# A change to a kernel

A Trainium2 kernel in raw Bass for eight cores. Each change is traced through the code before it is run; then its result is given, and at the end why.

## The inputs

From the reference program:

~~~python
kernel_name = 'mk_recurrent_d1_jaxref_2048_3093e5'
def setup_inputs(seed: int = 0):
    np.random.seed(seed)
    _w = jnp.asarray
    def _L0_attn_setup():
        import jax, jax.numpy as jnp
        import numpy as np
        D_MODEL = 2048
        N_STATE = 256
        RANK = 64
        LEVELS = int(np.log2(N_STATE))
        B, S = (4, 4096)
        def _apply_butterfly(state, A_factors):
            b, s, n = state.shape
            x = state.reshape((b, s) + (2,) * LEVELS)
            for lvl in range(LEVELS):
                ax = 2 + lvl
                x = jnp.moveaxis(jnp.tensordot(x, A_factors[lvl], axes=[[ax], [0]]), -1, ax)
            return x.reshape(b, s, n)
        key = jax.random.key(seed)
        ks = jax.random.split(key, 7)
        u = jax.random.normal(ks[0], (B, S, D_MODEL), dtype=jnp.float32)
        A_factors = jax.random.normal(ks[1], (LEVELS, 2, 2), dtype=jnp.float32)
        A_factors = A_factors / jnp.linalg.norm(A_factors, axis=-1, keepdims=True)
        W_b_rank = jax.random.normal(ks[2], (D_MODEL, RANK), dtype=jnp.float32) * (1.0 / np.sqrt(D_MODEL))
        W_b_state = jax.random.normal(ks[3], (RANK, N_STATE), dtype=jnp.float32) * (1.0 / np.sqrt(RANK))
        W_c_rank = jax.random.normal(ks[4], (N_STATE, RANK), dtype=jnp.float32) * (1.0 / np.sqrt(N_STATE))
        W_c_model = jax.random.normal(ks[5], (RANK, D_MODEL), dtype=jnp.float32) * (1.0 / np.sqrt(RANK))
        D_vec = jax.random.normal(ks[6], (D_MODEL,), dtype=jnp.float32) * 0.02
        return {'u': u, 'A_factors': A_factors, 'W_b_rank': W_b_rank, 'W_b_state': W_b_state, 'W_c_rank': W_c_rank, 'W_c_model': W_c_model, 'D_vec': D_vec}
    _L0_attn_in = _L0_attn_setup()
    def _L0_ffn_setup():
        import jax, jax.numpy as jnp
        import numpy as np
        QMAX = 127.0
        QMIN = -128.0
        key = jax.random.key(seed)
        k1, k2, k3 = jax.random.split(key, 3)
        B, N, D, O = (4, 4096, 2048, 2048)
        x = jax.random.normal(k1, (B, N, D), dtype=jnp.float32)
        weight = jax.random.normal(k2, (O, D), dtype=jnp.float32)
        bias = jax.random.normal(k3, (O,), dtype=jnp.float32)
        return {'x': x, 'weight': weight, 'bias': bias}
    _L0_ffn_in = _L0_ffn_setup()
    _d = {
        "L0_attn_u": _L0_attn_in["u"],
        "L0_attn_A_factors": _L0_attn_in["A_factors"],
        "L0_attn_W_b_rank": _L0_attn_in["W_b_rank"],
        "L0_attn_W_b_state": _L0_attn_in["W_b_state"],
        "L0_attn_W_c_rank": _L0_attn_in["W_c_rank"],
        "L0_attn_W_c_model": _L0_attn_in["W_c_model"],
        "L0_attn_D_vec": _L0_attn_in["D_vec"],
        "L0_ffn_weight": _L0_ffn_in["weight"],
        "L0_ffn_bias": _L0_ffn_in["bias"],
    }
    _x0 = _d["L0_attn_u"]
    _d["L0_attn_u"] = jax.random.normal(jax.random.fold_in(jax.random.key(seed), 1), (8, 4096, 2048), dtype=_x0.dtype)
    del _x0
    return _d
~~~

## The kernel

This version passes the check below.

~~~python
import numpy as np
import concourse.bass as bass
import concourse.mybir as mybir
from concourse.bass_utils import run_bass_kernel_spmd
from contextlib import ExitStack
F32 = mybir.dt.float32
F16 = mybir.dt.float16
ALU = mybir.AluOpType
AX = mybir.AxisListType
ACT = mybir.ActivationFunctionType
C = 32
NT = 16
D = 2048
EPS = 1e-5
M32 = float(1.5 * 2.0 ** 23)
M16 = 1536.0
NU = 6
NX = 4
SR = 8
NS = 4
NM, VS, QM, PW, RP, XS, A2 = 0, 1, 2, 3, 5, 7, 8
def ring(i, n):
    return 16 * (i // n + 1)
def build():
    nc = bass.Bass("TRN2", target_bir_lowering=False,
                   detect_race_conditions=False)
    u_h = nc.dram_tensor("u", [C * 128, D], F32, kind="ExternalInput").ap()
    A_h = nc.dram_tensor("A", [8, 2, 2], F32, kind="ExternalInput").ap()
    wbr_h = nc.dram_tensor("Wbr", [D, 64], F32, kind="ExternalInput").ap()
    wbs_h = nc.dram_tensor("Wbs", [64, 256], F32, kind="ExternalInput").ap()
    wcr_h = nc.dram_tensor("Wcr", [256, 64], F32, kind="ExternalInput").ap()
    wcm_h = nc.dram_tensor("Wcm", [64, D], F32, kind="ExternalInput").ap()
    dv_h = nc.dram_tensor("Dv", [D], F32, kind="ExternalInput").ap()
    wff_h = nc.dram_tensor("Wff", [D, D], F32, kind="ExternalInput").ap()
    bias_h = nc.dram_tensor("bias", [D], F32, kind="ExternalInput").ap()
    out_h = nc.dram_tensor("out", [C * 128, D], F32, kind="ExternalOutput").ap()
    with ExitStack() as es:
        sb = lambda n, s, dt=F32: es.enter_context(nc.sbuf_tensor(n, s, dt))
        pes = ExitStack()
        stg = [pes.enter_context(nc.sbuf_tensor(f"stg{i}", [128, D], F32)) for i in range(NS)]
        wq = pes.enter_context(nc.sbuf_tensor("wq", [128, 2, D], F16))
        pes.close()
        y16 = sb("y16", [128, 2, D], F16)
        zs = sb("zs", [128, 2, D], F16)
        xn = sb("xn", [128, 2, D], F16)
        uB5 = sb("ub5", [128, D])
        uB4 = sb("ub4", [128, D])
        ub = [sb(f"ub{i}", [128, D]) for i in range(4)] + [uB4, uB5]
        wT = sb("wT", [128, NT, D], F16)
        drep = sb("drep", [128, D], F16)
        brep = sb("brep", [128, D], F16)
        q32 = sb("q32", [128, D])
        v16 = sb("v16", [128, 2, D], F16)
        xT = sb("xT", [128, NX, NT, 128], F16)
        wbr16 = sb("wbr16", [128, NT, 64], F16)
        wcm16 = sb("wcm16", [128, D], F16)
        z2sb = sb("z2sb", [128, 2, 128], F16)
        stats = sb("stats", [128, SR, 16])
        wstat = sb("wstat", [128, NT, 4])
        exn = sb("exn", [128, 2])
        cst = sb("cst", [128, 1])
        ones32 = sb("ones32", [128, 128])
        ones16 = sb("ones16", [1, 128], F16)
        ident = sb("ident", [128, 128])
        ident16 = sb("ident16", [128, 128], F16)
        abuf = sb("abuf", [1, 32])
        arep = sb("arep", [64, 32])
        wbsA = sb("wbsA", [64, 256])
        wbsB = sb("wbsB", [64, 256])
        wbsT = sb("wbsT", [128, 2, 64])
        wcrS = sb("wcrS", [128, 2, 64])
        wsmT = sb("wsmT", [64, 128])
        wbrS = sb("wbrS", [128, NT, 64])
        ffnps = es.enter_context(nc.psum_tensor("ffnps", [128, D], F32))
        pps = ExitStack()
        tps = pps.enter_context(nc.psum_tensor("tps", [128, 2, NT, 128], F16))
        pps.close()
        zps = es.enter_context(nc.psum_tensor("zps", [128, D], F32))
        sem = lambda n: es.enter_context(nc.semaphore(n))
        ab_ld = sem("ab_ld")
        sm_ld = sem("sm_ld")
        wbr_ld = sem("wbr_ld")
        wcm_ld = sem("wcm_ld")
        row_ld = sem("row_ld")
        w_ld = [sem(f"w_ld{i}") for i in range(NS)]
        u_ld = [sem(f"u_ld{i}") for i in range(NU)]
        x_tr = [sem(f"x_tr{i}") for i in range(NX)]
        o_st = [sem(f"o_st{i}") for i in range(NU)]
        o_last = sem("o_last")
        d_cst = sem("d_cst")
        d_bf = sem("d_bf")
        d_ws = sem("d_ws")
        d_wd = sem("d_wd")
        d_we = sem("d_we")
        d_qm = sem("d_qm")
        d_pw = sem("d_pw")
        d_sc = sem("d_sc")
        d_v = sem("d_v")
        d_rnd = sem("d_rnd")
        d_t = sem("d_t")
        d_s = sem("d_s")
        d_y = sem("d_y")
        d_sg = sem("d_sg")
        d_out = sem("d_out")
        a_pre = sem("a_pre")
        a_wbr = sem("a_wbr")
        a_wq = sem("a_wq")
        a_we = sem("a_we")
        a_sum = sem("a_sum")
        a_sq = sem("a_sq")
        a_xn = sem("a_xn")
        a_z2 = sem("a_z2")
        a_zs = sem("a_zs")
        a_silu = sem("a_silu")
        p_pre = sem("p_pre")
        p_wt = sem("p_wt")
        p_z2 = sem("p_z2")
        p_z3 = sem("p_z3")
        p_ffn = sem("p_ffn")
        g_iota = sem("g_iota")
        g_pow = sem("g_pow")
        block = es.enter_context(nc.Block())
        st = lambda c, k, n=1: stats[:, c % SR, k:k + n]
        L = C - 1
        PARTS = [(0, 1024), (1024, 1536), (1536, 2048)]
        ycount = lambda c, h: 2 * c + h + 1 if c >= 2 else 2 * h + c + 1
        ybank = lambda c, h: h if c >= 2 else c
        zcount = lambda c, h: 4 * (c // 2) + 2 * h + c % 2 + 1
        @block.sync
        def _(sync):
            def uload(c):
                if c >= NU:
                    sync.wait_ge(o_st[c % NU], ring(c - NU, NU))
                sync.dma_start(out=ub[c % NU][:],
                               in_=u_h[c * 128:(c + 1) * 128, :]).then_inc(u_ld[c % NU], 16)
            def transpose(c):
                sync.wait_ge(d_v, c + 1)
                if c >= NX:
                    sync.wait_ge(p_ffn, ycount(c - NX, 1))
                sync.dma_start_transpose(out=xT[:, c % NX, :, :],
                                         in_=v16[:, c % 2, :]).then_inc(x_tr[c % NX], 16)
            sync.wait_ge(w_ld[0], 16)
            uload(0)
            uload(1)
            sync.dma_start(out=ub[3][0:64, :], in_=wcm_h).then_inc(wcm_ld, 16)
            uload(2)
            transpose(0)
            transpose(1)
            sync.wait_ge(a_pre, 6)
            uload(3)
            sync.wait_ge(a_wq, NT)
            sync.wait_ge(p_wt, NT)
            uload(4)
            transpose(2)
            transpose(3)
            uload(5)
            transpose(4)
            uload(6)
            transpose(5)
            uload(7)
            for a in range(4, C - 2, 2):
                if a + 4 < C:
                    uload(a + 4)
                transpose(a + 2)
                transpose(a + 3)
                if a + 5 < C:
                    uload(a + 5)
            for k, (lo, hi) in enumerate(PARTS):
                sync.wait_ge(d_out, L + k + 1)
                sync.dma_start(out=out_h[L * 128:C * 128, lo:hi],
                               in_=ub[L % NU][:, lo:hi]).then_inc(o_last, 16)
            for i in range(NU - 1):
                sync.wait_ge(o_st[(L - NU + 1 + i) % NU], ring(L - NU + 1 + i, NU))
            sync.wait_ge(o_last, 48)
        @block.scalar
        def _(scalar):
            scalar.preload_act_table(ACT.Silu)
            scalar.dma_start(out=abuf[:], in_=A_h.rearrange("a b c -> (a b c)").rearrange(
                "(a b) -> a b", a=1)).then_inc(ab_ld, 16)
            scalar.dma_start(out=wbsA[:], in_=wbs_h).then_inc(sm_ld, 16)
            scalar.dma_start(out=wcrS[:], in_=wcr_h.rearrange("(j p) n -> p j n", p=128)
                             ).then_inc(sm_ld, 16)
            scalar.dma_start(out=wbrS[:], in_=wbr_h.rearrange("(t p) n -> p t n", p=128)
                             ).then_inc(wbr_ld, 16)
            def evict(done, dst, src):
                scalar.wait_ge(p_pre, done)
                scalar.activation(out=dst, in_=src, func=ACT.Identity).then_inc(a_pre, 1)
            def quant(oc):
                scalar.wait_ge(d_ws, 3 * oc + 3)
                if oc >= 2:
                    scalar.wait_ge(p_wt, oc - 1)
                scalar.activation(out=wq[:, oc % 2, :], in_=stg[oc % NS][:], func=ACT.Identity,
                                  scale=wstat[:, oc, 2:3], bias=cst[:, 0:1]).then_inc(a_wq, 1)
            def wevict(oc):
                scalar.wait_ge(p_wt, oc + 1)
                scalar.activation(out=wT[:, 8:16, oc * 128:(oc + 1) * 128],
                                  in_=tps[:, oc % 2, 8:16, :],
                                  func=ACT.Identity).then_inc(a_we, 1)
            def msum(c):
                scalar.wait_ge(u_ld[c % NU], ring(c, NU))
                if c >= 1:
                    scalar.wait_ge(d_qm, c)
                if c >= SR:
                    scalar.wait_ge(d_y, 2 * (c - SR) + 2)
                scalar.activation(out=q32[:], in_=ub[c % NU][:], func=ACT.Identity,
                                  scale=-1.0 / D, accum_out=st(c, NM)).then_inc(a_sum, 1)
            def msquare(c):
                scalar.wait_ge(a_sum, c + 1)
                scalar.activation(out=q32[:], in_=ub[c % NU][:], func=ACT.Square,
                                  bias=st(c, NM), accum_out=st(c, VS)).then_inc(a_sq, 1)
            def moments(c):
                msum(c)
                msquare(c)
            def xnorm(c):
                scalar.wait_ge(d_v, c + 1)
                if c >= 2:
                    scalar.wait_ge(d_s, c - 1)
                scalar.activation(out=xn[:, c % 2, :], in_=v16[:, c % 2, :], func=ACT.Identity,
                                  scale=st(c, XS)).then_inc(a_xn, 1)
            def z2evict(p):
                scalar.wait_ge(p_z2, 2 * p + 2)
                if p >= 2:
                    scalar.wait_ge(p_z3, 4 * (p - 2) + 4)
                scalar.activation(out=z2sb[:, p % 2, :], in_=zps[:, 0:128] if p else ffnps[:, 1024:1152],
                                  func=ACT.Identity).then_inc(a_z2, 1)
            def zevict(c, h):
                if c >= 2:
                    scalar.wait_ge(d_out, c - 1)
                scalar.wait_ge(p_z3, zcount(c, h))
                scalar.activation(out=zs[:, c % 2, h * 1024:(h + 1) * 1024],
                                  in_=zps[:, (c % 2) * 1024:(c % 2 + 1) * 1024], func=ACT.Identity,
                                  scale=st(c, XS)).then_inc(a_zs, 1)
            def silu(c):
                scalar.wait_ge(d_y, ycount(c, 1))
                scalar.activation(out=y16[:, c % 2, :], in_=y16[:, c % 2, :],
                                  func=ACT.Silu).then_inc(a_silu, 1)
            evict(1, arep[:], ffnps[0:64, 0:32])
            evict(2, drep[:], zps[:])
            evict(3, brep[:], ffnps[:])
            evict(4, wbsT[:], ffnps[:, 0:128].rearrange("p (a b) -> p a b", a=2))
            evict(5, wsmT[:], ffnps[0:64, 512:640])
            scalar.wait_ge(d_cst, 7)
            SUM = {2: 0, 4: 1, 8: 2, 11: 3}
            for oc in range(NT):
                if oc in SUM:
                    msum(SUM[oc])
                if oc - 1 in SUM:
                    msquare(SUM[oc - 1])
                quant(oc)
                if oc >= 1:
                    wevict(oc - 1)
                if oc == 5:
                    evict(6, wcm16[:], ffnps[:])
                if oc == 7:
                    scalar.wait_ge(wbr_ld, 16)
                    scalar.activation(out=wbr16[:], in_=wbrS[:], func=ACT.Identity).then_inc(a_wbr, 1)
                if oc == 10:
                    z2evict(0)
            wevict(NT - 1)
            xnorm(0)
            xnorm(1)
            zevict(0, 0)
            zevict(1, 0)
            moments(4)
            zevict(0, 1)
            zevict(1, 1)
            silu(0)
            z2evict(1)
            xnorm(2)
            moments(5)
            silu(1)
            xnorm(3)
            for a in range(2, C, 2):
                zevict(a, 0)
                if a > 2:
                    silu(a - 1)
                if a > 2 and a + 3 < C:
                    moments(a + 3)
                zevict(a + 1, 0)
                if a > 2 and a + 4 < C:
                    moments(a + 4)
                zevict(a, 1)
                silu(a)
                zevict(a + 1, 1)
                if a == 2:
                    moments(a + 4)
                if a + 2 < C:
                    xnorm(a + 2)
                    z2evict(a // 2 + 1)
                    xnorm(a + 3)
            for k, (lo, hi) in enumerate(PARTS):
                scalar.wait_ge(d_y, 2 * L + k + 1)
                scalar.activation(out=y16[:, L % 2, lo:hi], in_=y16[:, L % 2, lo:hi],
                                  func=ACT.Silu).then_inc(a_silu, 1)
        @block.vector
        def _(vector):
            vector.memset(exn[:], -0.5).then_inc(d_cst, 1)
            vector.memset(ones32[:], 1.0).then_inc(d_cst, 1)
            vector.memset(ones16[:], 1.0).then_inc(d_cst, 1)
            vector.memset(cst[:, 0:1], M16).then_inc(d_cst, 1)
            vector.wait_ge(g_iota, 1)
            vector.tensor_single_scalar(out=ident[:], in_=ident[:], scalar=0.0,
                                        op=ALU.is_equal).then_inc(d_cst, 1)
            vector.wait_ge(d_cst, 5)
            vector.tensor_copy(out=ident16[:], in_=ident[:]).then_inc(d_cst, 1)
            vector.engine_nop().then_inc(d_cst, 1)
            vector.wait_ge(a_pre, 1)
            vector.wait_ge(sm_ld, 32)
            cur, nxt = wbsA, wbsB
            for lvl in range(8):
                s = 2 ** (7 - lvl)
                vsrc = cur.ap().rearrange("p (nb two s) -> p nb two s", two=2, s=s)
                vdst = nxt.ap().rearrange("p (nb two s) -> p nb two s", two=2, s=s)
                for j in range(2):
                    vector.tensor_scalar(out=vdst[:, :, j, :], in0=vsrc[:, :, 1, :],
                                         scalar1=arep[:, 4 * lvl + 2 + j:4 * lvl + 3 + j],
                                         scalar2=None, op0=ALU.mult).then_inc(d_bf, 1)
                for j in range(2):
                    vector.wait_ge(d_bf, 4 * lvl + 1 + j)
                    vector.scalar_tensor_tensor(out=vdst[:, :, j, :], in0=vsrc[:, :, 0, :],
                                                scalar=arep[:, 4 * lvl + j:4 * lvl + j + 1],
                                                in1=vdst[:, :, j, :], op0=ALU.mult,
                                                op1=ALU.add).then_inc(d_bf, 1)
                vector.wait_ge(d_bf, 4 * lvl + 4)
                cur, nxt = nxt, cur
            def wscale(oc):
                vector.wait_ge(w_ld[oc % NS], ring(oc, NS))
                vector.reduce_max(out=wstat[:, oc, 0:1], in_=stg[oc % NS][:], axis=AX.X,
                                  apply_absolute_value=True).then_inc(d_ws, 1)
                vector.wait_ge(d_ws, 3 * oc + 1)
                vector.tensor_scalar(out=wstat[:, oc, 1:2], in0=wstat[:, oc, 0:1], scalar1=1e-8,
                                     scalar2=1.0 / 127.0, op0=ALU.max,
                                     op1=ALU.mult).then_inc(d_ws, 1)
                vector.wait_ge(d_ws, 3 * oc + 2)
                vector.reciprocal(out=wstat[:, oc, 2:3], in_=wstat[:, oc, 1:2]).then_inc(d_ws, 1)
            def wback(oc):
                vector.wait_ge(a_wq, oc + 1)
                vector.tensor_scalar(out=wq[:, oc % 2, :], in0=wq[:, oc % 2, :], scalar1=M16,
                                     scalar2=wstat[:, oc, 1:2], op0=ALU.subtract,
                                     op1=ALU.mult).then_inc(d_wd, 1)
            def wevict(oc):
                vector.wait_ge(p_wt, oc + 1)
                vector.tensor_copy(out=wT[:, 0:8, oc * 128:(oc + 1) * 128],
                                   in_=tps[:, oc % 2, 0:8, :]).then_inc(d_we, 1)
            def rowmax(c):
                vector.wait_ge(a_sq, c + 1)
                vector.reduce_max(out=st(c, QM), in_=q32[:], axis=AX.X).then_inc(d_qm, 1)
                vector.tensor_scalar(out=st(c, PW), in0=st(c, VS), scalar1=127.0 * 127.0 / D,
                                     scalar2=127.0 * 127.0 * EPS, op0=ALU.mult,
                                     op1=ALU.add).then_inc(d_pw, 1)
                vector.wait_ge(d_qm, c + 1)
                vector.wait_ge(d_pw, 2 * c + 1)
                vector.scalar_tensor_tensor(out=st(c, PW + 1), in0=st(c, PW), scalar=1e-24,
                                            in1=st(c, QM), op0=ALU.mult,
                                            op1=ALU.max).then_inc(d_pw, 1)
            def scaled(c):
                vector.wait_ge(g_pow, c + 1)
                vector.tensor_scalar(out=st(c, XS), in0=st(c, PW + 1), scalar1=st(c, RP + 1),
                                     scalar2=st(c, RP), op0=ALU.mult,
                                     op1=ALU.mult).then_inc(d_sc, 1)
                vector.tensor_scalar(out=st(c, A2), in0=st(c, RP + 1), scalar1=127.0,
                                     scalar2=None, op0=ALU.mult).then_inc(d_sc, 1)
                if c >= 2:
                    vector.wait_ge(x_tr[(c - 2) % NX], ring(c - 2, NX))
                    vector.wait_ge(a_xn, c - 1)
                vector.wait_ge(d_sc, 2 * c + 2)
                vector.tensor_scalar(out=v16[:, c % 2, :], in0=ub[c % NU][:], scalar1=st(c, NM),
                                     scalar2=st(c, A2), op0=ALU.add,
                                     op1=ALU.mult).then_inc(d_v, 1)
            def rnd(c):
                vector.wait_ge(p_z2, 2 * (c // 2) + 2)
                sl = xT[:, c % NX, :, :].rearrange("p a b -> p (a b)")
                vector.tensor_scalar(out=sl, in0=sl, scalar1=M32, scalar2=M32, op0=ALU.add,
                                     op1=ALU.subtract).then_inc(d_rnd, 1)
            def yhalf(c, h):
                b = ybank(c, h)
                vector.wait_ge(p_ffn, ycount(c, h))
                if c == 0:
                    vector.wait_ge(a_wq, NT)
                vector.scalar_tensor_tensor(out=y16[:, c % 2, h * 1024:(h + 1) * 1024],
                                            in0=ffnps[:, b * 1024:(b + 1) * 1024],
                                            scalar=st(c, XS),
                                            in1=brep[:, h * 1024:(h + 1) * 1024],
                                            op0=ALU.mult, op1=ALU.add).then_inc(d_y, 1)
            def dterm(c):
                vector.wait_ge(a_xn, c + 1)
                vector.tensor_mul(out=xn[:, c % 2, :], in0=xn[:, c % 2, :],
                                  in1=drep[:]).then_inc(d_t, 1)
            def ssum(c):
                vector.wait_ge(d_t, c + 1)
                vector.wait_ge(a_zs, zcount(c, 1))
                vector.tensor_add(out=zs[:, c % 2, :], in0=zs[:, c % 2, :],
                                  in1=xn[:, c % 2, :]).then_inc(d_s, 1)
            def gate(c):
                vector.wait_ge(a_silu, c + 1)
                vector.wait_ge(d_s, c + 1)
                vector.tensor_mul(out=zs[:, c % 2, :], in0=zs[:, c % 2, :],
                                  in1=y16[:, c % 2, :]).then_inc(d_sg, 1)
                vector.wait_ge(d_sg, c + 1)
                vector.tensor_add(out=ub[c % NU][:], in0=zs[:, c % 2, :],
                                  in1=ub[c % NU][:]).then_inc(d_out, 1)
            for oc in range(NT):
                wscale(oc)
                if oc >= 1:
                    wback(oc - 1)
                if oc >= 2:
                    wevict(oc - 2)
                if oc == 4:
                    rowmax(0)
                if oc == 5:
                    scaled(0)
                if oc == 6:
                    rowmax(1)
                if oc == 7:
                    scaled(1)
                if oc == 10:
                    rowmax(2)
                if oc == 11:
                    rnd(0)
                    rnd(1)
            wback(NT - 1)
            yhalf(0, 0)
            wevict(NT - 2)
            wevict(NT - 1)
            rowmax(3)
            scaled(2)
            yhalf(1, 0)
            scaled(3)
            dterm(0)
            dterm(1)
            yhalf(0, 1)
            rowmax(4)
            ssum(0)
            ssum(1)
            rnd(2)
            rnd(3)
            scaled(4)
            yhalf(1, 1)
            gate(0)
            rowmax(5)
            gate(1)
            scaled(5)
            for a in range(2, C, 2):
                b = a + 1
                if a > 2:
                    yhalf(a - 1, 1)
                    if a + 2 < C:
                        scaled(a + 2)
                    gate(a - 1)
                yhalf(a, 0)
                if a > 2 and b + 2 < C:
                    rowmax(b + 2)
                dterm(a)
                if a > 2 and b + 2 < C:
                    scaled(b + 2)
                yhalf(a, 1)
                ssum(a)
                dterm(b)
                gate(a)
                yhalf(b, 0)
                if a + 2 < C:
                    rnd(a + 2)
                    rnd(b + 2)
                ssum(b)
                if a + 4 < C:
                    rowmax(a + 4)
            for k, (lo, hi) in enumerate(PARTS):
                if k >= 1:
                    vector.wait_ge(p_ffn, 2 * L + k + 1)
                    vector.scalar_tensor_tensor(out=y16[:, L % 2, lo:hi], in0=ffnps[:, lo:hi],
                                                scalar=st(L, XS), in1=brep[:, lo:hi],
                                                op0=ALU.mult, op1=ALU.add).then_inc(d_y, 1)
                vector.wait_ge(a_silu, L + k + 1)
                vector.wait_ge(d_s, C)
                vector.tensor_mul(out=zs[:, L % 2, lo:hi], in0=zs[:, L % 2, lo:hi],
                                  in1=y16[:, L % 2, lo:hi]).then_inc(d_sg, 1)
                vector.wait_ge(d_sg, L + k + 1)
                vector.tensor_add(out=ub[L % NU][:, lo:hi], in0=zs[:, L % 2, lo:hi],
                                  in1=ub[L % NU][:, lo:hi]).then_inc(d_out, 1)
        @block.tensor
        def _(tensor):
            tensor.wait_ge(ab_ld, 16)
            tensor.wait_ge(d_cst, 7)
            tensor.matmul(ffnps[0:64, 0:32], ones32[0:1, 0:64], abuf[:],
                          start=True, stop=True).then_inc(p_pre, 1)
            tensor.wait_ge(row_ld, 32)
            for og in range(4):
                mm = tensor.matmul(zps[:, og * 512:(og + 1) * 512], ones16[:],
                                   drep[0:1, og * 512:(og + 1) * 512], start=True, stop=True)
                if og == 3:
                    mm.then_inc(p_pre, 1)
            tensor.wait_ge(a_pre, 1)
            for og in range(4):
                mm = tensor.matmul(ffnps[:, og * 512:(og + 1) * 512], ones16[:],
                                   brep[0:1, og * 512:(og + 1) * 512], start=True, stop=True)
                if og == 3:
                    mm.then_inc(p_pre, 1)
            tensor.wait_ge(d_bf, 32)
            tensor.wait_ge(a_pre, 3)
            tensor.transpose(ffnps[0:128, 0:64], wbsA[:, 0:128], ident[0:64, 0:64])
            tensor.transpose(ffnps[0:128, 64:128], wbsA[:, 128:256],
                             ident[0:64, 0:64]).then_inc(p_pre, 1)
            tensor.wait_ge(a_pre, 4)
            for k in range(2):
                col = 512 + 64 * k
                tensor.matmul(ffnps[0:64, col:col + 64], wcrS[:, 0, :], wbsT[:, 0, :],
                              start=True, stop=False)
                mm = tensor.matmul(ffnps[0:64, col:col + 64], wcrS[:, 1, :], wbsT[:, 1, :],
                                   start=False, stop=True)
                if k == 1:
                    mm.then_inc(p_pre, 1)
            def wtile(oc):
                tensor.wait_ge(d_wd, oc + 1)
                if oc >= 2:
                    tensor.wait_ge(d_we, oc - 1)
                    tensor.wait_ge(a_we, oc - 1)
                for t in range(NT):
                    mm = tensor.transpose(tps[:, oc % 2, t, :], wq[:, oc % 2, t * 128:(t + 1) * 128],
                                          ident16[:])
                    if t == NT - 1:
                        mm.then_inc(p_wt, 1)
            def z2(p):
                for c in (2 * p, 2 * p + 1):
                    tensor.wait_ge(x_tr[c % NX], ring(c, NX))
                if p >= 1:
                    tensor.wait_ge(a_zs, 4 * (p - 1) + 4)
                for t in range(NT):
                    for k in range(2):
                        h = 64 * k
                        mm = tensor.matmul(zps[h:h + 64, 0:128] if p else ffnps[h:h + 64, 1024:1152],
                                           wbr16[:, t, :], xT[:, (2 * p + k) % NX, t, :],
                                           start=(t == 0), stop=(t == NT - 1))
                        if t == NT - 1:
                            mm.then_inc(p_z2, 1)
            def z3(p, h):
                if h == 0:
                    tensor.wait_ge(a_z2, p + 1)
                    if p >= 1:
                        tensor.wait_ge(a_zs, 4 * (p - 1) + 4)
                else:
                    tensor.wait_ge(a_zs, 4 * p + 2)
                for j in range(2):
                    og = 2 * h + j
                    for k in range(2):
                        r = 64 * k
                        mm = tensor.matmul(zps[:, (2 * k + j) * 512:(2 * k + j + 1) * 512],
                                           z2sb[r:r + 64, p % 2, :],
                                           wcm16[r:r + 64, og * 512:(og + 1) * 512],
                                           start=True, stop=True)
                        if j == 1:
                            mm.then_inc(p_z3, 1)
            def ffn(c, h, t0=0, t1=NT):
                if t0 == 0:
                    tensor.wait_ge(d_rnd, c + 1)
                    if c >= 2:
                        tensor.wait_ge(d_y, ycount(c - 1, h) if c >= 3 else h + 3)
                    elif h == 1:
                        tensor.wait_ge(d_y, c + 1)
                b = ybank(c, h)
                for t in range(t0, t1):
                    for k in range(2):
                        mm = tensor.matmul(ffnps[:, (2 * b + k) * 512:(2 * b + k + 1) * 512],
                                           xT[:, c % NX, t, :],
                                           wT[:, t, (2 * h + k) * 512:(2 * h + k + 1) * 512],
                                           start=(t == 0), stop=(t == NT - 1))
                        if t == NT - 1 and k == 1:
                            mm.then_inc(p_ffn, 1)
            wtile(0)
            wtile(1)
            wtile(2)
            tensor.wait_ge(a_pre, 5)
            tensor.wait_ge(wcm_ld, 16)
            for og in range(4):
                mm = tensor.matmul(ffnps[:, og * 512:(og + 1) * 512], wsmT[:],
                                   ub[3][0:64, og * 512:(og + 1) * 512], start=True, stop=True)
                if og == 3:
                    mm.then_inc(p_pre, 1)
            for oc in range(3, 10):
                wtile(oc)
            tensor.wait_ge(a_wbr, 1)
            tensor.wait_ge(a_pre, 6)
            z2(0)
            wtile(10)
            tensor.wait_ge(d_we, 8)
            tensor.wait_ge(a_we, 8)
            ffn(0, 0, 0, 5)
            wtile(11)
            ffn(0, 0, 5, 11)
            wtile(12)
            ffn(0, 0, 11, 16)
            wtile(13)
            tensor.wait_ge(a_z2, 1)
            ffn(1, 0, 0, 5)
            wtile(14)
            ffn(1, 0, 5, 10)
            wtile(15)
            ffn(1, 0, 10, 16)
            tensor.wait_ge(d_we, NT)
            tensor.wait_ge(a_we, NT)
            z3(0, 0)
            ffn(0, 1)
            z3(0, 1)
            ffn(1, 1, 0, 8)
            z2(1)
            ffn(1, 1, 8, 16)
            for p in range(1, C // 2):
                a, b = 2 * p, 2 * p + 1
                z3(p, 0)
                ffn(a, 0)
                ffn(a, 1)
                z3(p, 1)
                ffn(b, 0)
                if b + 1 < C:
                    z2(p + 1)
                    ffn(b, 1)
            tensor.wait_ge(d_y, 2 * (L - 1) + 2)
            for og in (2, 3):
                for t in range(NT):
                    mm = tensor.matmul(ffnps[:, og * 512:(og + 1) * 512], xT[:, L % NX, t, :],
                                       wT[:, t, og * 512:(og + 1) * 512],
                                       start=(t == 0), stop=(t == NT - 1))
                    if t == NT - 1:
                        mm.then_inc(p_ffn, 1)
        @block.gpsimd
        def _(gpsimd):
            gpsimd.iota(ident[:], pattern=[[1, 128]], base=0, channel_multiplier=-1,
                        allow_small_or_imprecise_dtypes=True).then_inc(g_iota, 1)
            def wload(oc):
                if oc >= NS:
                    gpsimd.wait_ge(a_wq, oc - NS + 1)
                gpsimd.dma_start(out=stg[oc % NS][:],
                                 in_=wff_h[oc * 128:(oc + 1) * 128, :]).then_inc(w_ld[oc % NS], 16)
            gpsimd.dma_start(out=drep[0:1, :], in_=dv_h.rearrange("(a b) -> a b", a=1)
                             ).then_inc(row_ld, 16)
            gpsimd.dma_start(out=brep[0:1, :], in_=bias_h.rearrange("(a b) -> a b", a=1)
                             ).then_inc(row_ld, 16)
            gpsimd.wait_ge(sm_ld, 32)
            wload(0)
            wload(1)
            wload(2)
            wload(3)
            def power(c):
                gpsimd.wait_ge(d_pw, 2 * c + 2)
                gpsimd.tensor_tensor(out=st(c, RP, 2), in0=st(c, PW, 2), in1=exn[:],
                                     op=ALU.pow).then_inc(g_pow, 1)
            def store(c):
                gpsimd.wait_ge(d_out, c + 1)
                gpsimd.dma_start(out=out_h[c * 128:(c + 1) * 128, :],
                                 in_=ub[c % NU][:]).then_inc(o_st[c % NU], 16)
            gpsimd.wait_ge(d_cst, 7)
            for oc in range(NS, NT):
                wload(oc)
                if oc == 7:
                    power(0)
                if oc == 9:
                    power(1)
                if oc == 14:
                    power(2)
            power(3)
            power(4)
            store(0)
            power(5)
            for a in range(2, C, 2):
                store(a - 1)
                if a > 2 and a + 3 < C:
                    power(a + 3)
                store(a)
                if a + 4 < C:
                    power(a + 4)
    return nc
_CACHED = None
def _get_nc():
    global _CACHED
    if _CACHED is None:
        _CACHED = build()
    return _CACHED
def kernel(L0_attn_u, L0_attn_A_factors, L0_attn_W_b_rank, L0_attn_W_b_state,
           L0_attn_W_c_rank, L0_attn_W_c_model, L0_attn_D_vec, L0_ffn_weight,
           L0_ffn_bias):
    nc = _get_nc()
    f = lambda a: np.ascontiguousarray(np.asarray(a), dtype=np.float32)
    base = {
        "A": f(L0_attn_A_factors), "Wbr": f(L0_attn_W_b_rank),
        "Wbs": f(L0_attn_W_b_state), "Wcr": f(L0_attn_W_c_rank),
        "Wcm": f(L0_attn_W_c_model), "Dv": f(L0_attn_D_vec),
        "Wff": f(L0_ffn_weight), "bias": f(L0_ffn_bias),
    }
    u = f(L0_attn_u)
    in_maps = [dict(base, u=np.ascontiguousarray(u[i])) for i in range(8)]
    res = run_bass_kernel_spmd(nc, in_maps, core_ids=list(range(8)))
    return np.stack([np.asarray(res.results[i]["out"], dtype=np.float32)
                     for i in range(8)], axis=0)
~~~

## The check

Each version is built for the chip and then run in the instruction-level simulator with its race detector on. The run must end, and the outputs must be finite and agree with the reference within bounds. A version can fail by a data race, a semaphore race, a deadlock, NaN or inf, wrong values, a read of memory that it has not written, or a refusal by the build. The simulator fills memory that was never written with NaN and refuses most reads of bytes that still belong to an earlier tile.

## Change 1, to the kernel above

~~~diff
--- before.py
+++ after.py
@@ -193,8 +193,8 @@
                                   scale=wstat[:, oc, 2:3], bias=cst[:, 0:1]).then_inc(a_wq, 1)
             def wevict(oc):
                 scalar.wait_ge(p_wt, oc + 1)
-                scalar.activation(out=wT[:, 8:16, oc * 128:(oc + 1) * 128],
-                                  in_=tps[:, oc % 2, 8:16, :],
+                scalar.activation(out=wT[:, 4:16, oc * 128:(oc + 1) * 128],
+                                  in_=tps[:, oc % 2, 4:16, :],
                                   func=ACT.Identity).then_inc(a_we, 1)
             def msum(c):
                 scalar.wait_ge(u_ld[c % NU], ring(c, NU))
@@ -340,8 +340,8 @@
                                      op1=ALU.mult).then_inc(d_wd, 1)
             def wevict(oc):
                 vector.wait_ge(p_wt, oc + 1)
-                vector.tensor_copy(out=wT[:, 0:8, oc * 128:(oc + 1) * 128],
-                                   in_=tps[:, oc % 2, 0:8, :]).then_inc(d_we, 1)
+                vector.tensor_copy(out=wT[:, 0:4, oc * 128:(oc + 1) * 128],
+                                   in_=tps[:, oc % 2, 0:4, :]).then_inc(d_we, 1)
             def rowmax(c):
                 vector.wait_ge(a_sq, c + 1)
                 vector.reduce_max(out=st(c, QM), in_=q32[:], axis=AX.X).then_inc(d_qm, 1)
~~~

### Trace

1. The diff in order.
   - Hunk 1, scalar `wevict`: ScalarE now copies `tps[:, oc % 2, 4:16, :]` to `wT[:, 4:16, ...]`, where it copied 8:16. The wait on `p_wt` and the increment of `a_we` are unchanged.
   - Hunk 2, vector `wevict`: VectorE now copies rows 0:4, where it copied 0:8. The wait on `p_wt` and the increment of `d_we` are unchanged.

2. Are all bytes of `wT` still written once? For each `oc`, VectorE writes t = 0..3 and ScalarE t = 4..15, in columns `oc*128:(oc+1)*128`. The union is 0..15 with no overlap. Shapes agree: [128, 4, 128] and [128, 12, 128] on both sides. The output is SBUF fp16 and the input PSUM fp16, which both engines may read. Legal.

3. Does TensorE read `wT` too early? `ffn(0, 0, 0, 5)` reads t = 0..4 in columns 0..1023, so oc 0..7. t = 4 now comes from ScalarE. The lines before it are `tensor.wait_ge(d_we, 8)` and `tensor.wait_ge(a_we, 8)`, so both engines have finished oc 0..7. `z3(0, 0)` and the h = 1 matmuls follow waits for NT on both semaphores. Closed.

4. Is a `tps` slot overwritten too early? `wtile(oc)` for oc >= 2 waits `d_we >= oc - 1` and `a_we >= oc - 1`. For oc = 2 that is one eviction by each engine, for oc = 15 fourteen. Slot oc % 2 was last used by oc - 2, so both readers are done. Later `zps`, in the same PSUM bytes, is first written after both counts reach 16. Closed.

5. Which banks do the two copies touch? `tps` is [128, 2, 16, 128] fp16, so one t takes 256 bytes and one slot 4096 bytes, two banks of 2 KiB. In slot 0, t = 0..7 is the first bank and t = 8..15 the second. The old cut at 8 fell on the boundary, giving each engine its own bank. The new cut at 4 falls at byte 1024. VectorE reads bytes 0..1023 of the first bank; ScalarE reads bytes 1024..2047 of that bank and all of the second. Both span all 128 partitions, hence the same bank and all four quadrants.

6. Does anything order the two reads of one `oc`? Both wait only `p_wt >= oc + 1` before their copy. VectorE's `wevict(oc)` follows `wback(oc + 1)`, which waits `a_wq >= oc + 2`, so it follows `quant(oc + 1)`. ScalarE issues `wevict(oc)` after that same `quant(oc + 1)`. That places VectorE after the quantisation, not after ScalarE's eviction. No wait by VectorE on `a_we` exists, nor by ScalarE on `d_we`. For oc = 0 and oc = 7 the reads are unordered, though VectorE's `wscale` and `wback` tend to delay it.

7. Can they actually meet at the end? VectorE does `wback(15)`, `yhalf(0, 0)`, `wevict(14)`, `wevict(15)`. `yhalf(0, 0)` needs `p_ffn` 1, which TensorE gives before `wtile(13)`. ScalarE finishes `quant(15)` and `wevict(14)`, then takes `wevict(15)`. TensorE does `wtile(14)`, five t steps of `ffn(1, 0)`, and `wtile(15)`. Its sixteenth `p_wt` can release both waiting engines at once. VectorE reads 512 elements and ScalarE 1536 from t = 4 upward, so both start in the first bank together. The overlap is likely here.

8. Is a pair of reads harmful? The Trainium skill, PSUM page, says two engines on one bank and quadrant collide even at disjoint columns, ScalarE reads against VectorE reads included; the reads then return wrong data with an error. The bytes do not overlap, so a detector that compares bytes, or only pairs with a write, would see nothing.

9. Do other places share a bank in this way? `z2evict(0)` reads `ffnps` bank 2 while `yhalf(0, 0)` reads banks 0 and 1. The tail cuts `PARTS` at 1024 and 1536, which are bank edges. Those places keep engines apart by bank.

10. Forecast: counts, coverage and slot reuse hold, so deadlock and wrong values from ordering are not expected. The fault is the shared first bank of each `tps` slot, read by ScalarE and VectorE with no order between them, most plainly at oc = 15. A bank conflict is the likeliest failure; the remaining doubt is whether read against read is checked.

Verdict before the run: it fails with a data race (chance of passing: 36 in 100).

### Result

The version failed with a data race.

~~~text
PsumBankConflict: PSUM bank conflict (core 0): DVE READ(tps) and the earlier Activation READ(tps) both use PSUM bank 4, partitions 0-31, and nothing orders them: the earlier instruction is Activation instruction #12 and engine DVE is only synchronized with Activation instructions through #11.
Prior Instruction I-236 : ACT Activation out=[dt.float16@wT_set+8192:[[32768, 128], [2048, 12], [1, 128]]] in=[dt.float16@tps_set+512:[[4096, 128], [1, 1536]], 0, 1, 0] func=ActivationFunctionType.Identity  update:S[a_we]++1
Current Instruction I-984 : DVE TensorCopy out=[dt.float16@wT_set:[[32768, 128], [2048, 4], [1, 128]]] in=[dt.float16@tps_set:[[4096, 128], [1, 512]]]  update:S[d_we]++1
~~~

## Trying a fix

Steps 5 and 6 found it: DVE's `tps_set` read and Activation #12's at +512 are the two `wevict(0)` copies in bank 4, unordered because DVE is synchronized only through #11. VectorE must wait for that tile's `a_we`; this keeps the 4/12 split and covers every `oc`.

~~~diff
--- before.py
+++ after.py
@@ -341,4 +341,5 @@
             def wevict(oc):
                 vector.wait_ge(p_wt, oc + 1)
+                vector.wait_ge(a_we, oc + 1)
                 vector.tensor_copy(out=wT[:, 0:4, oc * 128:(oc + 1) * 128],
                                    in_=tps[:, oc % 2, 0:4, :]).then_inc(d_we, 1)
~~~

Each VectorE copy now follows ScalarE's copy of the same tile. Slot reuse is already ordered through TensorE's waits on `d_we` and `a_we`. A cycle is the new risk, but ScalarE issues `wevict(oc)` right after `quant(oc + 1)`, needs only `p_wt`, and VectorE's earlier work already supplies that path. `a_we` is raised by ScalarE alone, in order. A conflict hidden elsewhere is the small remaining doubt. Chance of passing: 93 in 100.

The patched version passed the check.

The run confirms that the `a_we` wait ends the reported conflict; the patched version was not run on a chip. The fault is cured: every pair is ordered and the 4/12 split stays. The two copies of one tile can no longer overlap, even for `t` = 8..15 in the other bank. The forecast's "right after `quant(oc + 1)`" is false for `oc` = 15: there `wevict(15)` follows `wevict(14)`, and no cycle arises.

## Why change 1 failed

The rule is on the Trainium skill's PSUM page, which measured ScalarE-read against VectorE-read in one bank and quadrant: an error and mostly wrong data, even at disjoint columns. Before the change the same order was missing, but the cut at 8 gave each engine its own bank. By that page a chip would go wrong when the two reads overlap in time; this version was not run on one.

The trace in hindsight. The forecast was right, by the right cause. Step 5 decided it with the cut at byte 1024, and step 6 with the missing order.

Step 4 is false in "is first written after both counts reach 16": `zps` is first written before any `wtile`, by the `drep` broadcast, which `evict(2, drep[:], zps[:])` reads out before TensorE passes its wait for `a_pre` 3. What follows both counts is the first write of `zps` after the use of `tps`, in `z3(0, 0)`, so the slot reuse still holds. Step 6 is inexact for `oc` = 15, where no `wback(16)` exists; in the failing version nothing orders that pair either.

Step 9 holds: `z2evict(0)` reads `ffnps[:, 1024:1152]`, which is bank 2, and `yhalf(0, 0)` reads banks 0 and 1. At the tail the engines kept apart are VectorE, which reads `ffnps`, and TensorE, which writes it; ScalarE's work there is on `y16` in SBUF.

Step 7's simultaneous start at `oc` = 15 is a likelihood that no run shows. The result settles step 10's doubt: read against read is checked.

To carry over. When a change moves the split of a PSUM tile between ScalarE and VectorE, compute the cut in bytes against the 2 KiB bank; unordered accesses by two engines within one bank and quadrant conflict even on disjoint columns, read against read included.
